# A change to a kernel

A Trainium2 kernel in raw Bass. Each change is traced through the code before it is run; then its result is given, and at the end why.

## The inputs

From the reference program:

~~~python
kernel_name = 'mk_adj_resnorm_d2_adj_r2_3d3980'
~~~

The reference program's inputs, by name, type and shape:

~~~text
x: float32 [64, 128, 128]
adj: float32 [128, 128]
L0_gnn_W: float32 [128, 384]
L1_gnn_Wg0: float32 [128, 128]
L1_gnn_bg0: float32 [128]
L1_gnn_Wg1: float32 [128, 128]
L1_gnn_bg1: float32 [128]
L1_gnn_Wih: float32 [4, 512, 128]
L1_gnn_Whh: float32 [4, 512, 128]
L1_gnn_bih: float32 [4, 512]
L1_gnn_bhh: float32 [4, 512]
~~~

## The kernel

This version passes the check below. Parts that the changes do not touch are left out, as marked.

~~~python
from contextlib import ExitStack
import concourse.bass as bass
from concourse import mybir
F32 = mybir.dt.float32
F32R = mybir.dt.float32r
BF16 = mybir.dt.bfloat16
ALU = mybir.AluOpType
ACT = mybir.ActivationFunctionType
AX = mybir.AxisListType
D = 128
HEADS = 4
HD = D // HEADS
GB = 4
GW = GB * D
EPS = 1e-5
MASKED = -1e30
ATTN_LAG = 4
UNROLL = 4
UB = 8
UW = UB * D
MAX_SKIP = 4
GATE_I, GATE_F, GATE_G, GATE_O = range(4)
BANK = ((4, 2, 6, 7), (3, 1, 5, 0))
def need(eng, sem, n):
    if isinstance(n, int) and n <= 0:
        return
    eng.wait_ge(sem, n)
def lstm_slots():
    slots = [(1, 0, 0), (1, 0, 1)]
    for p in range(2, MAX_SKIP + 1):
        slots += [(p, s, None) for s in range(p)]
    return slots
def slot_gates(step):
    return [GATE_I, GATE_G, GATE_O] if step == 0 else [GATE_I, GATE_G, GATE_F, GATE_O]
def adjacent_residual_kernel(nc, x_cols, x_rows, adj, adj_t, w_qkv, w_g0, b_g0, w_g1, b_g1,
# ... lines 36 to 40 left out
    with ExitStack() as top:
        def sb(name, shape, dt=F32, ctx=top):
            return ctx.enter_context(nc.sbuf_tensor(name, shape, dt))
        def sem(name):
            return top.enter_context(nc.semaphore(name))
        psum = top.enter_context(nc.psum_tensor("psum", [D, 8, GW], F32))
        def sems2(name):
            return [sem(f"{name}{c}") for c in range(2)]
# ... lines 49 to 57 left out
        zero = sb("zero", [D, 2 * GB])
        eps = sb("eps", [D, 2 * GB])
        minus_half = sb("minus_half", [D, 2 * GB])
        b_lstm = sb("b_lstm", [D, MAX_SKIP, 4])
        with ExitStack() as ctx:
            def s1(name, shape, dt=F32):
                return sb(name, shape, dt, ctx)
# ... lines 65 to 131 left out
            def holds(it, lag):
                return not isinstance(it, int) or 0 <= it - lag < groups
            def last_with_pv(it):
                return isinstance(it, int) and it == groups + 1
            def norms(it):
                return holds(it, 3) and not (isinstance(it, int) and it == groups + 2)
            def iterations(eng, body):
                begin = ATTN_LAG + 1
                turns = (groups - begin) // UNROLL
                for it in range(begin):
                    body(it, it % UNROLL)
                with eng.Fori(0, turns) as turn:
                    for it in range(begin, begin + UNROLL):
                        body(turn * UNROLL + it, it % UNROLL)
                for it in range(begin + turns * UNROLL, groups + ATTN_LAG):
                    body(it, it % UNROLL)
            def slot_dmas(it, j, lag):
                return (it - j) * 8 + 16 * ((j - lag) // 2)
            def cols(g, width=GW):
                return bass.ds(g * width, width)
            def phase1_sync(sp):
                def body(it, j):
                    fixed = isinstance(it, int)
                    used = it - 1 if fixed else sp.snap(it - 1)
                    passed = it - 3 if fixed else sp.snap(it - 3)
                    at, at2 = ((it - lag) * GW if fixed else sp.snap((it - lag) * GW) for lag in (0, 2))
                    if holds(it, 0):
                        need(sp, v_mm, used)
                        sp.dma_start(xt[:, j % 2], x_cols[:, bass.ds(at, GW)]).then_inc(xt_in[j % 2], 16)
                    if isinstance(it, int) and it == 0:
                        for dst, src in ((adjt_sb[:], adj_t), (adj_sb[:], adj), (ident[:], eye), (wg0[:], w_g0), (wg1[:], w_g1),
                                         (bg0[:], b_g0), (bg1[:], b_g1), (b_raw[:, 0], b_ih), (b_raw[:, 1], b_hh)):
                            sp.dma_start(dst, src).then_inc(consts_in, 16)
                    if isinstance(it, int) and 1 <= it <= 3:
                        if it == 3:
                            sp.dma_start(w_in1[:], w_ih[:, 0]).then_inc(w1_in, 16)
                        for n in (2 * it - 2, 2 * it - 1):
                            need(sp, w_split, n - 1)
                            src = (w_ih if n % 2 == 0 else w_hh)[:, 1 + n // 2]
                            sp.dma_start(w_raw[:, n % 2], src).then_inc(w_in[n % 2], 16)
                    if holds(it, 2):
                        need(sp, res_ready, passed)
                        sp.dma_start(xr[:, j % 2], x_rows[:, bass.ds(at2, GW)]).then_inc(xr_in[j % 2], 16)
                sp.dma_start(wq[:], w_qkv).then_inc(wq_in, 16)
                iterations(sp, body)
                for s in x1_kept:
                    sp.wait_ge(s, 16 * (groups // 2))
                sp.wait_ge(w1_in, 16)
            N_CONSTS = 9
            def phase1_tensor(pe):
                def transposes_of_p(it, j, b):
                    n = (it - 2) * GB + b
                    pe.wait_ge(exp_ready, n + 1)
                    need(pe, pt_ready, n - 1)
                    for h in range(HEADS):
                        mm = nc.tensor.transpose(psum[:, 5 + b % 2, h * D:(h + 1) * D],
                                                 pr[:, j % 2, b, h * D:(h + 1) * D], ident[:])
                    mm.then_inc(pt_mm, 1)
                def probs_times_v(it, j, b):
                    g = it - 2
                    n = g * GB + b
                    pe.wait_ge(pt_ready, n + 1)
                    if b == 0:
                        pe.wait_ge(v_ready, g + 1)
                        need(pe, *((ot_ready, g) if holds(it, 3) else (bias1_ready, 1)))
                    for h in range(HEADS):
                        mm = nc.tensor.matmul(psum[HD * h:HD * h + HD, 7, b * D:(b + 1) * D],
                                              v_sb[:, (j + 2) % 4, b * D + HD * h:b * D + HD * h + HD],
                                              pt[:, b % 2, h * D:(h + 1) * D], start=True, stop=True)
                    mm.then_inc(pv_mm, 1)
                def scores(it, j, b):
# ... lines 203 to 209 left out
                    nc.tensor.matmul(bank, ident_bf[:], mask_bf[:].rearrange("p h k -> p (h k)"),
                                     start=True, stop=False)
                    nc.tensor.matmul(bank, q_sb[:, (j + 1) % 2, b * D:(b + 1) * D],
                                     k_sb[(j + 1) % 2][:, :, b * D:(b + 1) * D],
                                     start=False, stop=True).then_inc(score_mm, 1)
                def attention_rows(it, j, drained):
# ... lines 216 to 219 left out
                    elif last_with_pv(it - 1):
                        pe.wait_ge(att_ready, g)
                    else:
                        pe.wait_ge(y1_ready, g)
                    for b in range(GB):
# ... lines 225 to 227 left out
                def first_layer_y(it, j):
                    g = it - 3
                    pe.wait_ge(x1_ready, g + 1)
                    if not norms(it):
                        pe.wait_ge(y1_ready, g)
                    else:
                        pe.wait_ge(att_ready, g + (2 if last_with_pv(it) else 1))
                    for b in range(GB):
                        mm = nc.tensor.matmul(psum[:, 0, b * D:(b + 1) * D], x1[:, (j + 1) % 2, b * D:(b + 1) * D],
                                              adjt_sb[:], start=True, stop=True)
                    mm.then_inc(y1_mm, 1)
                def first_layer_h(it, j, drained):
                    g = it - 3
                    pe.wait_ge(y1_ready, g + 1)
                    if holds(it, 4):
                        pe.wait_ge(y2_ready, it - 3)
                    elif not drained:
                        pe.wait_ge(k_ready, it + 1)
                    for b in range(GB):
                        mm = nc.tensor.matmul(psum[:, 1, b * D:(b + 1) * D], y1[:, (j + 1) % 2, b * D:(b + 1) * D],
                                              wg0[:], start=True, stop=True)
                    mm.then_inc(h1_mm, 1)
                def second_layer_y(it, j, drained):
                    g = it - 4
                    pe.wait_ge(h1_ready, g + 1)
                    if not drained:
                        pe.wait_ge(k_ready, it + 1)
                    for b in range(GB):
                        mm = nc.tensor.matmul(psum[:, 1, b * D:(b + 1) * D], h1[:, j % 2, b * D:(b + 1) * D],
                                              adjt_sb[:], start=True, stop=True)
                    mm.then_inc(y2_mm, 1)
                def second_layer_h(it, j, drained):
                    g = it - 4
                    pe.wait_ge(y2_ready, g + 1)
                    if drained:
                        need(pe, h2_added, g)
                    else:
                        pe.wait_ge(v_ready, it + 1)
                    nc.tensor.matmul(psum[:, 2, :], wg1[:], y2[:, j % 2, :], start=True, stop=True).then_inc(h2_mm, 1)
                def lstm_product(c, k, gate, bank_read, n):
                    pe.wait_ge(bank_read, n)
                    nc.tensor.matmul(psum[:, BANK[c][gate], :], w_in1[:, gate * D:(gate + 1) * D],
                                     h2_cols[:, cols(UB // GB * c + k)], start=True, stop=True).then_inc(gate_mm[c], 1)
                def body(it, j):
                    first, drained = isinstance(it, int) and it == 0, not holds(it, 0)
                    drained_late = isinstance(it, int) and it > groups + 1
                    if isinstance(it, int) and it > groups + 2:
                        return
                    if holds(it, 0):
                        pe.wait_ge(xt_in[j % 2], slot_dmas(it, j, 0) + 16)
                        need(pe, *((y1_ready, it - 3) if holds(it, 4) else (q_ready, it)))
                        nc.tensor.matmul(psum[:, 0, :], wq[:, 0:D], xt[:, j % 2, :],
                                         start=True, stop=True).then_inc(q_mm, 1)
                        need(pe, *((h1_added, it - 3) if holds(it, 4) else (k_ready, it)))
                        nc.tensor.matmul(psum[:, 1, :], wq[:, D:2 * D], xt[:, j % 2, :],
                                         start=True, stop=True).then_inc(k_mm, 1)
                        need(pe, *((h2_added, it - 4) if holds(it, 5) else (v_ready, it)))
                        for b in range(GB):
                            mm = nc.tensor.matmul(psum[:, 2, b * D:(b + 1) * D], xt[:, j % 2, b * D:(b + 1) * D],
# ... lines 287 to 316 left out
                    if last_with_pv(it):
                        pe.wait_ge(w1_in, 16)
                        pe.wait_ge(h2_ready, UB // GB + 1)
                        transposes_of_p(it, j, 3)
                        probs_times_v(it, j, 2)
                        probs_times_v(it, j, 3)
                        attention_rows(it + 1, j + 1, drained)
                        lstm_product(0, 0, GATE_I, shifted, groups * GB)
                    if last_with_pv(it):
                        lstm_product(0, 0, GATE_G, pt_ready, groups * GB)
# ... lines 327 to 335 left out
                    if drained_late:
                        lstm_product(1, 0, GATE_I, shifted, groups * GB)
                        lstm_product(1, 0, GATE_G, pt_ready, groups * GB)
                        first_layer_y(it, j)
                        second_layer_y(it, j, drained)
                        lstm_product(0, 1, GATE_I, gate_ready[0], 1)
                        first_layer_h(it, j, drained)
                        second_layer_h(it, j, drained)
# ... lines 344 to 352 left out
            def phase1_scalar(act):
                def exps(it, j, b):
                    n = (it - 1) * GB + b
                    act.wait_ge(shifted, n + 1)
                    need(act, pt_mm, n - 7)
                    need(act, den_ready, n - 7)
                    nc.scalar.activation(pr[:, (j + 1) % 2, b, :], sc[:, b % 2, :], ACT.Exp).then_inc(exp_ready, 1)
                def copies_of_pt(it, b):
                    n = (it - 2) * GB + b
                    act.wait_ge(pt_mm, n + 1)
                    need(act, pv_mm, n - 1)
                    nc.scalar.activation(pt[:, b % 2, :], psum[:, 5 + b % 2, :], ACT.Copy).then_inc(pt_ready, 1)
                def copy_of_y2(it, j):
                    act.wait_ge(y2_mm, it - 3)
                    nc.scalar.activation(y2[:, j % 2, :], psum[:, 1, :], ACT.Copy).then_inc(y2_ready, 1)
                def relu_of_h2(it, j):
                    act.wait_ge(h2_added, it - 3)
                    nc.scalar.activation(h2_cols[:, cols(it - 4)], h2a[:, j % 2, :], ACT.Relu).then_inc(h2_ready, 1)
                def store_x1(it, j):
                    act.wait_ge(x1_ready, it - 3)
                    act.dma_start(x1_rows[:, cols(it - 4)], x1[:, j % 2]).then_inc(x1_kept[j % 2], 16)
                def relu_of_h1(it, j):
                    act.wait_ge(h1_added, it - 2)
                    need(act, y2_mm, it - 4)
                    nc.scalar.activation(h1[:, (j + 1) % 2, :], h1a[:, (j + 1) % 2, :], ACT.Relu).then_inc(h1_ready, 1)
                def copy_of_ot(it, j):
                    act.wait_ge(pv_mm, (it - 1) * GB)
                    need(act, ot_rows, it - 3)
                    nc.scalar.activation(ot[:, j % 2, :], psum[:, 7, :], ACT.Copy).then_inc(ot_ready, 1)
                def body(it, j):
                    late = isinstance(it, int) and it >= groups + 2
                    if isinstance(it, int) and it == groups + 3:
                        copy_of_y2(it, j)
                        step_gate(act, 1, 0, 0, 2)
                        relu_of_h2(it, j)
                        return
                    if holds(it, 0):
                        need(act, score_mm, (it - 1) * GB)
# ... lines 391 to 394 left out
                        for h in range(HEADS):
                            ins = nc.scalar.activation(k_sb[j % 2][HD * h:HD * h + HD, h, :],
                                                       psum[HD * h:HD * h + HD, 1, :], ACT.Copy)
                        ins.then_inc(k_ready, 1)
                    if holds(it, 2):
                        copies_of_pt(it, 0)
# ... lines 401 to 412 left out
                    if holds(it, 3):
# ... lines 414 to 417 left out
                        for b in range(GB):
                            ins = nc.scalar.activation(x1[:, s3, b * D:(b + 1) * D], res[:, s3, b * D:(b + 1) * D],
                                                       ACT.Identity, bias=nmr[:, s3, b:b + 1], scale=rstd[:, s3, b:b + 1])
                        ins.then_inc(x1_ready, 1)
                    if holds(it, 2) and not last_with_pv(it):
                        copies_of_pt(it, 2)
# ... lines 424 to 459 left out
            def phase1_vector(dve):
# ... lines 461 to 464 left out
                for h in range(HEADS):
                    ins = nc.vector.tensor_scalar(mask_bf[:, h, :], adj_sb[:], 0.0, MASKED, ALU.is_equal, ALU.mult)
                ins.then_inc(mask_ready, 1)
                nc.vector.tensor_reduce(deg_col[:], adj_sb[:], AX.X, ALU.add).then_inc(setup_dve, 1)
                nc.vector.tensor_tensor(b_lstm[:], b_raw[:, 0], b_raw[:, 1], ALU.add)
                dve.wait_ge(setup_dve, 2)
                nc.vector.tensor_scalar(bias0[:], bg0[:], deg_col[:, 0:1], None, ALU.mult).then_inc(setup_dve, 1)
                dve.wait_ge(degree_mm, 1)
                nc.vector.tensor_scalar(bias1[:], psum[:, 7, 0:D], bg1[:, 0:1], None, ALU.mult).then_inc(bias1_ready, 1)
                dve.wait_ge(setup_dve, 3)
                dve.wait_ge(bias1_ready, 1)
                def max_of(it, j, b):
                    n = (it - 1) * GB + b
                    dve.wait_ge(score_mm, n + 1)
                    nc.vector.tensor_reduce(mx[:, b % 2, :], psum[:, 3 + b % 2, :].rearrange("p (h k) -> p h k", h=HEADS),
                                            AX.X, ALU.max).then_inc(max_ready, 1)
                def shift(it, j, b):
                    n = (it - 1) * GB + b
                    dve.wait_ge(max_ready, n + 1)
                    need(dve, exp_ready, n - 1)
                    nc.vector.tensor_tensor(sc[:, b % 2, :].rearrange("p (h k) -> p h k", h=HEADS),
                                            psum[:, 3 + b % 2, :].rearrange("p (h k) -> p h k", h=HEADS),
                                            mx[:, b % 2, :].unsqueeze(2).to_broadcast([D, HEADS, D]),
                                            ALU.subtract).then_inc(shifted, 1)
                def sums(it, j, b):
                    n = (it - 1) * GB + b
                    dve.wait_ge(exp_ready, n + 1)
                    nc.vector.tensor_reduce(den[:, (j + 3) % 4, b * HEADS:(b + 1) * HEADS],
                                            pr[:, (j + 1) % 2, b, :].rearrange("p (h k) -> p h k", h=HEADS),
                                            AX.X, ALU.add).then_inc(den_ready, 1)
                def add_h2_bias(it, j):
                    dve.wait_ge(h2_mm, it - 3)
                    need(dve, h2_ready, it - 4)
                    nc.vector.tensor_tensor(h2a[:, j % 2, :].rearrange("p (b t) -> p b t", b=GB),
                                            psum[:, 2, :].rearrange("p (b t) -> p b t", b=GB),
                                            bias1[:].unsqueeze(1).to_broadcast([D, GB, D]),
                                            ALU.add).then_inc(h2_added, 1)
                def scaled_attention(it, j):
                    g3 = it - 3
                    dve.wait_ge(den_ready, (g3 + 1) * GB)
                    nc.vector.reciprocal(rden[:], den[:, (j + 1) % 4, :]).then_inc(rden_ready, 1)
                    dve.wait_ge(rden_ready, g3 + 1)
                    dve.wait_ge(ot_rows, g3 + 1)
                    need(dve, res_ready, g3 - 1)
                    nc.vector.tensor_tensor(att[:, (j + 1) % 2, :].rearrange("p (a d) -> p a d", d=HD),
                                            psum[:, 0, :].rearrange("p (a d) -> p a d", d=HD),
                                            rden[:].unsqueeze(2).to_broadcast([D, GB * HEADS, HD]),
                                            ALU.mult).then_inc(att_ready, 1)
                def statistics(it, j):
                    dve.wait_ge(res_ready, it - 2)
                    for b in range(GB):
                        ins = nc.vector.bn_stats(st6[:, b, :], res[:, (j + 1) % 2, b * D:(b + 1) * D])
                    ins.then_inc(stats_ready, 1)
                def moments(it, j):
                    dve.wait_ge(stats_ready, it - 2)
                    nc.vector.tensor_copy(tick[:, 1:2], tick[:, 0:1])
                    for b in range(GB):
                        ins = nc.vector.bn_aggr(mv[:, (j + 1) % 2, b, :], st6[:, b, :])
                    ins.then_inc(moments_ready, 1)
                def body(it, j):
                    g3 = it - 3
                    if isinstance(it, int) and it == groups + 2:
                        step_cell(dve, 0, 0, 0)
                    if holds(it, 0):
                        dve.wait_ge(v_mm, it + 1)
                        need(dve, pv_mm, (it - 3) * GB)
                        nc.vector.tensor_copy(v_sb[:, j % 4, :], psum[:, 2, :]).then_inc(v_ready, 1)
                    if norms(it):
                        scaled_attention(it, j)
                    if holds(it, 1):
                        max_of(it, j, 0)
                        shift(it, j, 0)
                    if norms(it):
                        statistics(it, j)
                        moments(it, j)
                    if holds(it, 1):
                        max_of(it, j, 1)
                        shift(it, j, 1)
                        sums(it, j, 0)
                        max_of(it, j, 2)
                        sums(it, j, 1)
                        shift(it, j, 2)
                    if holds(it, 4) and norms(it):
                        add_h2_bias(it, j)
                    if last_with_pv(it):
                        scaled_attention(it + 1, j + 1)
                        statistics(it + 1, j + 1)
                        moments(it + 1, j + 1)
                    if holds(it, 1):
                        max_of(it, j, 3)
                        sums(it, j, 2)
                        shift(it, j, 3)
                    if holds(it, 3):
                        dve.wait_ge(h1_mm, g3 + 1)
                        need(dve, h1_ready, g3 - 1)
                        nc.vector.tensor_tensor(h1a[:, (j + 1) % 2, :].rearrange("p (b t) -> p b t", b=GB),
                                                psum[:, 1, :].rearrange("p (b t) -> p b t", b=GB),
                                                bias0[:].unsqueeze(1).to_broadcast([D, GB, D]),
                                                ALU.add).then_inc(h1_added, 1)
                    if holds(it, 4) and not norms(it):
                        add_h2_bias(it, j)
                    if isinstance(it, int) and it == groups + 2:
                        step_h(dve, 0, 0, 0)
                    if holds(it, 1):
                        sums(it, j, 3)
                iterations(dve, body)
            def phase1_gpsimd(pool):
                for k_slot in k_sb:
                    nc.gpsimd.memset(k_slot[:], 0.0).then_inc(k_zeroed, 1)
                nc.gpsimd.memset(minus_half[:], -0.5).then_inc(half_set, 1)
                nc.gpsimd.memset(eps[:], EPS).then_inc(half_set, 1)
                nc.gpsimd.memset(zero[:], 0.0).then_inc(half_set, 1)
                pool.wait_ge(half_set, 3)
                for n in range(6):
                    p, part = n // 2, n % 2
                    pool.wait_ge(w_in[n % 2], 16 * (n // 2 + 1))
                    nc.gpsimd.tensor_copy(w_hi[:, p, part, :], w_raw[:, n % 2, :]).then_inc(w_hi_done, 1)
                    pool.wait_ge(w_hi_done, n + 1)
                    nc.gpsimd.tensor_tensor(w_lo[:, p, part, :], w_raw[:, n % 2, :],
                                            w_hi[:, p, part, :].bitcast(F32), ALU.subtract).then_inc(w_split, 1)
                def norm(it, j):
                    g3 = it - 3
                    s3 = (j + 1) % 2
                    pool.wait_ge(att_ready, g3 + 1)
                    pool.wait_ge(xr_in[s3], slot_dmas(it, j, 3) + 16)
                    need(pool, x1_ready, g3 - 1)
                    nc.gpsimd.tensor_tensor(res[:, s3, :], att[:, s3, :], xr[:, s3, :], ALU.add).then_inc(res_ready, 1)
                    pool.wait_ge(moments_ready, g3 + 1)
                    nc.gpsimd.tensor_tensor(veps[:, s3, :], mv[:, s3, :, 1], eps[:, 0:GB], ALU.add).then_inc(veps_ready, 1)
                    nc.gpsimd.tensor_tensor(neg_mean[:], zero[:, 0:GB], mv[:, s3, :, 0], ALU.subtract).then_inc(neg_ready, 1)
                    pool.wait_ge(veps_ready, g3 + 1)
                    need(pool, x1_ready, g3 - 1)
                    nc.gpsimd.tensor_tensor(rstd[:, s3, :], veps[:, s3, :], minus_half[:, 0:GB], ALU.pow).then_inc(rstd_ready, 1)
                    pool.wait_ge(neg_ready, g3 + 1)
                    pool.wait_ge(rstd_ready, g3 + 1)
                    nc.gpsimd.tensor_tensor(nmr[:, s3, :], neg_mean[:], rstd[:, s3, :], ALU.mult).then_inc(shift_ready, 1)
                def body(it, j):
                    if norms(it):
                        norm(it, j)
                    if last_with_pv(it):
                        norm(it + 1, j + 1)
                iterations(pool, body)
        with ExitStack() as ctx:
            def s2(name, shape, dt=F32):
                return [sb(f"{name}{c}", shape, dt, ctx) for c in range(2)]
            h_all = s2("h_all", [D, UB, D])
            h_split = s2("h_split", [D, 2, UB, D], F32R)
            cell = s2("cell", [D, GW])
            tanh_c = s2("tanh_c", [D, GW])
            h_step = s2("h_step", [D, GW])
            h_step_split = s2("h_step_split", [D, 2, GW], F32R)
            ig = s2("ig", [D, GW])
            fc = s2("fc", [D, GW])
            res2 = s2("res2", [D, 2, GW])
            unit_stats = s2("unit_st6", [D, 2 * GB, 6])
            unit_moments = s2("unit_mv", [D, 2 * GB, 2])
            unit_veps = s2("unit_veps", [D, 2 * GB])
            unit_rstd = s2("unit_rstd", [D, 2 * GB])
            unit_neg_mean = s2("unit_neg_mean", [D, 2 * GB])
            unit_nmr = s2("unit_nmr", [D, 2 * GB])
            out_sb = s2("out_sb", [D, 2, GW])
            prod_ready, cell_ready, tanh_ready, h_ready, hi_ready, split_ready = (
                sems2("prod_ready"), sems2("cell_ready"), sems2("tanh_ready"), sems2("h_ready"),
                sems2("hi_ready"), sems2("split_ready"))
            veps2_ready, neg2_ready, shift2_ready = sems2("veps2_ready"), sems2("neg2_ready"), sems2("shift2_ready")
            rows_mm, res2_ready, stats2_ready, moments2_ready, rstd2_ready, out_ready, out_sent = (
                sems2("rows_mm"), sems2("res2_ready"), sems2("stats2_ready"), sems2("moments2_ready"),
                sems2("rstd2_ready"), sems2("out_ready"), sems2("out_sent"))
            n_slots = len(slots)
            gates_before = [sum(len(slot_gates(s)) for _, s, _ in slots[:k]) for k in range(n_slots + 1)]
            n_gates = gates_before[-1]
            splits = n_slots - 1
            prods_before = [sum(2 for _, s, _ in slots[:k] if s > 0) for k in range(n_slots + 1)]
            n_prods = prods_before[-1]
            def gate_user(k, gate):
                for kk in range(k - 1, -1, -1):
                    if gate in slot_gates(slots[kk][1]):
                        return gates_before[kk] + slot_gates(slots[kk][1]).index(gate) + 1
                return None
            def width(slot):
                p, _, half = slot
                return GW if half is not None else UB * (D // p)
            def in_windows(ap, p, s):
                return ap[..., s:D // p * p:p] if D % p else ap[..., s::p]
            def shaped(ap, slot):
                p, _, half = slot
                b = UB // 2 if half is not None else UB
                return ap[:, 0:width(slot)].rearrange("p (b w) -> p b w", b=b)
            def h_view(ap, slot):
                p, s, half = slot
                if half is not None:
                    return ap[:, half * UB // 2:(half + 1) * UB // 2, :]
                return ap[:, :, s:D // p * p - p + s + 1:p]
            def step_gate(act, c, i, k, m):
                p, s, _ = slots[k]
                gate = slot_gates(s)[m]
                n = width(slots[k])
                if k > 0 and m == 0:
                    act.wait_ge(cell_ready[c], i * n_slots + k)
                if k > 0 and gate == GATE_O:
                    act.wait_ge(h_ready[c], i * n_slots + k)
                act.wait_ge(gate_mm[c], i * n_gates + (gates_before[k] + m + 1))
                nc.scalar.activation(gates[c][:, gate, 0:n], psum[:, BANK[c][gate], 0:n],
                                     ACT.Tanh if gate == GATE_G else ACT.Sigmoid,
                                     bias=b_lstm[:, p - 1, gate:gate + 1]).then_inc(gate_ready[c], 1)
            def step_tanh(act, c, i, k):
                n = width(slots[k])
                act.wait_ge(cell_ready[c], i * n_slots + (k + 1))
                nc.scalar.activation(tanh_c[c][:, 0:n], cell[c][:, 0:n], ACT.Tanh).then_inc(tanh_ready[c], 1)
            def step_cell(dve, c, i, k):
# ... lines 675 to 677 left out
                if slots[k][1] == 0:
                    nc.vector.tensor_tensor(cell[c][:, 0:n], g_in[:, GATE_I], g_in[:, GATE_G],
                                            ALU.mult).then_inc(cell_ready[c], 1)
                else:
                    nc.vector.tensor_tensor(ig[c][:, 0:n], g_in[:, GATE_I], g_in[:, GATE_G],
                                            ALU.mult).then_inc(prod_ready[c], 1)
                    dve.wait_ge(gate_ready[c], i * n_gates + (gates_before[k] + 3))
                    nc.vector.tensor_tensor(fc[c][:, 0:n], g_in[:, GATE_F], cell[c][:, 0:n],
                                            ALU.mult).then_inc(prod_ready[c], 1)
                    dve.wait_ge(prod_ready[c], i * n_prods + prods_before[k + 1])
                    nc.vector.tensor_tensor(cell[c][:, 0:n], ig[c][:, 0:n], fc[c][:, 0:n],
                                            ALU.add).then_inc(cell_ready[c], 1)
            def step_h(dve, c, i, k):
                slot = slots[k]
                dve.wait_ge(tanh_ready[c], i * n_slots + (k + 1))
                dve.wait_ge(gate_ready[c], i * n_gates + gates_before[k + 1])
                if slot[1] == slot[0] - 1:
                    h32 = h_view(h_all[c], slot)
                    hi, lo = (h_view(h_split[c][:, x], slot) for x in range(2))
                else:
                    h32 = shaped(h_step[c], slot)
                    hi, lo = (shaped(h_step_split[c][:, x], slot) for x in range(2))
                nc.vector.tensor_tensor(h32, shaped(gates[c][:, GATE_O], slot), shaped(tanh_c[c], slot),
                                        ALU.mult).then_inc(h_ready[c], 1)
                if k < n_slots - 1:
                    dve.wait_ge(h_ready[c], i * n_slots + (k + 1))
                    nc.vector.tensor_copy(hi, h32).then_inc(hi_ready[c], 1)
                    dve.wait_ge(hi_ready[c], i * splits + (k + 1))
                    nc.vector.tensor_tensor(lo, h32, hi.bitcast(F32), ALU.subtract).then_inc(split_ready[c], 1)
            n_pairs = units // 2
            EARLY = 4
            def pairs(eng, body, tail):
                body(0, False)
                with eng.Fori(1, n_pairs) as i:
                    body(i, True)
                tail(n_pairs)
            def pair_cols(i, c, half):
                return bass.ds(i * (2 * UW) + (c * UW + half * GW), GW)
            def phase2_tensor(pe):
                def products(c, i, k, with_previous, part):
                    slot = slots[k]
                    p, s, half = slot
                    n = width(slot)
                    order = slot_gates(s)
                    if k == 0 and with_previous:
                        pe.wait_ge(gate_ready[c], i * n_gates)
                    def bank_free(gate):
                        last = gate_user(k, gate)
                        if last is not None:
                            pe.wait_ge(gate_ready[c], i * n_gates + last)
                        elif gate == GATE_F and with_previous:
                            pe.wait_ge(res2_ready[c], i * 2)
                    def product(gate, source, w_part, x_part, **flags):
                        bank = psum[:, BANK[c][gate], 0:n]
                        weights = (w_hi, w_lo)[w_part][:, p - 2, source, gate * D:(gate + 1) * D]
                        if source == 0:
                            return nc.tensor.matmul(shaped(bank, slot), weights, h_view(h_split[c][:, x_part], slot), **flags)
                        return nc.tensor.matmul(bank, weights, h_step_split[c][:, x_part, 0:n], **flags)
                    def input_products(gate):
                        bank_free(gate)
                        product(gate, 0, 0, 0, start=True, stop=False)
                        product(gate, 0, 1, 0, start=False, stop=False)
                        product(gate, 0, 0, 1, start=False, stop=False)
                    if part == "inputs":
                        for gate in (GATE_I, GATE_G, GATE_O):
                            input_products(gate)
                        return
                    if p == 1:
                        for gate in order:
                            bank_free(gate)
                            nc.tensor.matmul(psum[:, BANK[c][gate], 0:n], w_in1[:, gate * D:(gate + 1) * D],
                                             h2_cols[:, pair_cols(i, c, half)], start=True, stop=True).then_inc(gate_mm[c], 1)
                        return
                    source, opens = (1, False) if s > 0 else (0, True)
                    pe.wait_ge(hi_ready[c], i * splits + k)
                    for gate in order[:2]:
                        if opens:
                            bank_free(gate)
                        product(gate, source, 0, 0, start=opens, stop=False)
                        product(gate, source, 1, 0, start=False, stop=False)
                    if s > 0:
                        input_products(GATE_F)
                    pe.wait_ge(split_ready[c], i * splits + k)
                    for gate in order[:2]:
                        product(gate, source, 0, 1, start=False, stop=True).then_inc(gate_mm[c], 1)
                    for gate in order[2:]:
                        if opens:
                            bank_free(gate)
                        product(gate, source, 0, 0, start=opens, stop=False)
                        product(gate, source, 1, 0, start=False, stop=False)
                        product(gate, source, 0, 1, start=False, stop=True).then_inc(gate_mm[c], 1)
                def rows(c, i, half, bank):
                    if half == 0:
                        pe.wait_ge(h_ready[c], i * n_slots)
                        pe.wait_ge(gate_ready[c], i * n_gates)
                    elif bank == GATE_F:
                        pe.wait_ge(res2_ready[c], i * 2 - 1)
                    for b in range(GB):
                        mm = nc.tensor.transpose(psum[:, BANK[c][bank], b * D:(b + 1) * D],
                                                 h_all[c][:, half * GB + b, :], ident[:])
                    mm.then_inc(rows_mm[c], 1)
                def body(i, with_previous):
                    for k in range(n_slots):
                        for c in range(2):
                            if slots[k][1] > 0 and not (c == 0 and slots[k][1] == 1 and k > EARLY):
                                products(c, i, k, with_previous, "inputs")
                            if with_previous or (k > 0 and (k, c) != (1, 0)):
                                products(c, i, k, with_previous, "rest")
                            if c == 0 and k >= EARLY and slots[k][1] == 0:
                                products(0, i, k + 1, with_previous, "inputs")
                            if with_previous and k < 2:
                                rows(c, i, k, GATE_F)
                def tail(i):
                    for c in range(2):
                        rows(c, i, 0, GATE_F)
                        rows(c, i, 1, GATE_I)
                pairs(pe, body, tail)
            def phase2_scalar(act):
                def normalized(c, i, batches):
                    if batches[0] == 0:
                        act.wait_ge(shift2_ready[c], i)
                    for b in batches:
                        at = slice(b % GB * D, (b % GB + 1) * D)
                        ins = nc.scalar.activation(out_sb[c][:, b // GB, at], res2[c][:, b // GB, at], ACT.Identity,
                                                   bias=unit_nmr[c][:, b:b + 1], scale=unit_rstd[c][:, b:b + 1])
                    if batches[-1] == UB - 1:
                        ins.then_inc(out_ready[c], 1)
                def body(i, with_previous):
                    for k, slot in enumerate(slots):
                        if k == 2 and not with_previous:
                            phase1_over(act)
                        for c in range(2):
                            if not with_previous and (k, c) == (0, 0):
                                continue
                            for m in range(len(slot_gates(slot[1]))):
                                if k > 0 or with_previous:
                                    step_gate(act, c, i, k, m)
                            step_tanh(act, c, i, k)
                            if with_previous and 5 <= k < 9:
                                normalized(c, i, range(2 * (k - 5), 2 * (k - 5) + 2))
                    if with_previous:
                        for c in range(2):
                            act.wait_ge(out_sent[c], i * 16)
                def tail(i):
                    for c in range(2):
                        normalized(c, i, range(UB))
                pairs(act, body, tail)
            def phase2_vector(dve):
                def residual(c, i, half, bank):
                    dve.wait_ge(rows_mm[c], i * 2 - 1 + half)
                    nc.vector.tensor_tensor(res2[c][:, half, :], psum[:, BANK[c][bank], :],
                                            x1_rows[:, pair_cols(i - 1, c, half)], ALU.add).then_inc(res2_ready[c], 1)
                def statistics(c, i, half):
                    dve.wait_ge(res2_ready[c], i * 2 - 1 + half)
                    for b in range(half * GB, (half + 1) * GB):
                        ins = nc.vector.bn_stats(unit_stats[c][:, b, :], res2[c][:, half, b % GB * D:(b % GB + 1) * D])
                    ins.then_inc(stats2_ready[c], 1)
                def moments(c, i):
                    dve.wait_ge(stats2_ready[c], i * 2)
                    nc.vector.tensor_copy(tick[:, 1:2], tick[:, 0:1])
                    for b in range(UB):
                        ins = nc.vector.bn_aggr(unit_moments[c][:, b, :], unit_stats[c][:, b, :])
                    ins.then_inc(moments2_ready[c], 1)
                def body(i, with_previous):
                    for k in range(n_slots):
                        if k == 2 and not with_previous:
                            phase1_over(dve)
                        for c in range(2):
                            if not with_previous and (k, c) == (0, 0):
                                continue
                            step_cell(dve, c, i, k)
                            if with_previous:
                                if k < 2:
                                    residual(c, i, k, GATE_F)
                                elif k < 4:
                                    statistics(c, i, k - 2)
                                elif k == 4:
                                    moments(c, i)
                            step_h(dve, c, i, k)
                    if with_previous:
                        for c in range(2):
                            dve.wait_ge(out_ready[c], i)
                def tail(i):
                    for c in range(2):
                        residual(c, i, 0, GATE_F)
                        residual(c, i, 1, GATE_I)
                        statistics(c, i, 0)
                        statistics(c, i, 1)
                        moments(c, i)
                pairs(dve, body, tail)
            def phase2_gpsimd(pool):
                with pool.Fori(1, n_pairs + 1) as i:
                    for c in range(2):
                        pool.wait_ge(moments2_ready[c], i)
                        nc.gpsimd.tensor_tensor(unit_veps[c][:], unit_moments[c][:, :, 1], eps[:], ALU.add).then_inc(veps2_ready[c], 1)
                        nc.gpsimd.tensor_tensor(unit_neg_mean[c][:], zero[:], unit_moments[c][:, :, 0], ALU.subtract).then_inc(neg2_ready[c], 1)
                        pool.wait_ge(veps2_ready[c], i)
                        nc.gpsimd.tensor_tensor(unit_rstd[c][:], unit_veps[c][:], minus_half[:], ALU.pow).then_inc(rstd2_ready[c], 1)
                        pool.wait_ge(neg2_ready[c], i)
                        pool.wait_ge(rstd2_ready[c], i)
                        nc.gpsimd.tensor_tensor(unit_nmr[c][:], unit_neg_mean[c][:], unit_rstd[c][:], ALU.mult).then_inc(shift2_ready[c], 1)
            def phase2_sync(sp):
                with sp.Fori(0, n_pairs) as i:
                    for c in range(2):
                        at = sp.snap(i * (2 * UW) + c * UW)
                        sp.wait_ge(out_ready[c], i + 1)
                        sp.dma_start(out[:, bass.ds(at, UW)],
                                     out_sb[c][:].rearrange("p a b -> p (a b)")).then_inc(out_sent[c], 16)
                for c in range(2):
                    sp.wait_ge(out_sent[c], 16 * n_pairs)
        def phase1_over(eng):
            eng.wait_ge(h2_ready, groups)
            for kept in x1_kept:
                eng.wait_ge(kept, 16 * (groups // 2))
        with nc.Block() as block:
            @block.sync
            def _(sp):
                phase1_sync(sp)
                phase2_sync(sp)
            @block.tensor
            def _(pe):
                phase1_tensor(pe)
                phase2_tensor(pe)
            @block.scalar
            def _(act):
                phase1_scalar(act)
                phase2_scalar(act)
            @block.vector
            def _(dve):
                phase1_vector(dve)
                phase2_vector(dve)
            @block.gpsimd
            def _(pool):
                phase1_gpsimd(pool)
                phase2_gpsimd(pool)
def kernel(x, adj, L0_gnn_W, L1_gnn_Wg0, L1_gnn_bg0, L1_gnn_Wg1, L1_gnn_bg1,
           L1_gnn_Wih, L1_gnn_Whh, L1_gnn_bih, L1_gnn_bhh):
    import numpy as np
    import concourse.bacc as bacc
    from concourse.bass_utils import run_bass_kernel_spmd
    x, adj = np.asarray(x), np.asarray(adj)
    batches, nodes, feats = x.shape
    arrays = {
        "x_cols": x.transpose(2, 0, 1).reshape(feats, batches * nodes),
        "x_rows": x.transpose(1, 0, 2).reshape(nodes, batches * feats),
        "adj": adj,
        "adj_t": adj.T,
        "w_qkv": np.asarray(L0_gnn_W),
        "w_g0": np.asarray(L1_gnn_Wg0),
        "b_g0": np.broadcast_to(np.asarray(L1_gnn_bg0)[None, :], (nodes, feats)),
        "w_g1": np.asarray(L1_gnn_Wg1),
        "b_g1": np.asarray(L1_gnn_bg1)[:, None],
        "w_ih": np.asarray(L1_gnn_Wih).transpose(2, 0, 1),
        "w_hh": np.asarray(L1_gnn_Whh).transpose(2, 0, 1),
        "b_ih": np.asarray(L1_gnn_bih).reshape(-1, 4, feats).transpose(2, 0, 1),
# ... lines 933 to 937 left out
    args = [nc.dram_tensor(name, a.shape, mybir.dt.from_np(a.dtype), kind="ExternalInput").ap()
            for name, a in arrays.items()]
    out = nc.dram_tensor("out", (nodes, batches * feats), F32, kind="ExternalOutput").ap()
    adjacent_residual_kernel(nc, *args, out)
    result = run_bass_kernel_spmd(nc, [arrays], core_ids=[0])
    rows = result.results[0]["out"]
    return rows.reshape(nodes, batches, feats).transpose(1, 0, 2)
~~~

## The check

Each version is built for the chip and then run in the instruction-level simulator with its race detector on. The run must end, and the outputs must be finite and agree with the reference within bounds. A version can fail by a data race, a semaphore race, a deadlock, NaN or inf, wrong values, a read of memory that it has not written, or a refusal by the build. The simulator fills memory that was never written with NaN and refuses most reads of bytes that still belong to an earlier tile.

## Change 1, to the kernel above

~~~diff
--- before.py
+++ after.py
@@ -793,15 +793,12 @@
                         rows(c, i, 1, GATE_I)
                 pairs(pe, body, tail)
             def phase2_scalar(act):
-                def normalized(c, i, batches):
-                    if batches[0] == 0:
-                        act.wait_ge(shift2_ready[c], i)
+                def normalized(c, batches):
                     for b in batches:
                         at = slice(b % GB * D, (b % GB + 1) * D)
                         ins = nc.scalar.activation(out_sb[c][:, b // GB, at], res2[c][:, b // GB, at], ACT.Identity,
                                                    bias=unit_nmr[c][:, b:b + 1], scale=unit_rstd[c][:, b:b + 1])
-                    if batches[-1] == UB - 1:
-                        ins.then_inc(out_ready[c], 1)
+                    return ins
                 def body(i, with_previous):
                     for k, slot in enumerate(slots):
                         if k == 2 and not with_previous:
@@ -814,13 +811,20 @@
                                     step_gate(act, c, i, k, m)
                             step_tanh(act, c, i, k)
                             if with_previous and 5 <= k < 9:
-                                normalized(c, i, range(2 * (k - 5), 2 * (k - 5) + 2))
+                                if k == 5:
+                                    act.wait_ge(shift2_ready[c], i)
+                                ins = normalized(c, range(2 * (k - 5), 2 * (k - 5) + 2))
+                                if k == 8:
+                                    ins.then_inc(out_ready[c], 1)
                     if with_previous:
                         for c in range(2):
                             act.wait_ge(out_sent[c], i * 16)
                 def tail(i):
                     for c in range(2):
-                        normalized(c, i, range(UB))
+                        for half in range(2):
+                            act.wait_ge(shift2_ready[c], i + half)
+                            last = (c, half) == (1, 1)
+                            normalized(c, range(half * GB, half * GB + (2 if last else GB))).then_inc(out_ready[c], 1)
                 pairs(act, body, tail)
             def phase2_vector(dve):
                 def residual(c, i, half, bank):
@@ -832,10 +836,10 @@
                     for b in range(half * GB, (half + 1) * GB):
                         ins = nc.vector.bn_stats(unit_stats[c][:, b, :], res2[c][:, half, b % GB * D:(b % GB + 1) * D])
                     ins.then_inc(stats2_ready[c], 1)
-                def moments(c, i):
-                    dve.wait_ge(stats2_ready[c], i * 2)
+                def moments(c, n_stats, batches):
+                    dve.wait_ge(stats2_ready[c], n_stats)
                     nc.vector.tensor_copy(tick[:, 1:2], tick[:, 0:1])
-                    for b in range(UB):
+                    for b in batches:
                         ins = nc.vector.bn_aggr(unit_moments[c][:, b, :], unit_stats[c][:, b, :])
                     ins.then_inc(moments2_ready[c], 1)
                 def body(i, with_previous):
@@ -852,39 +856,55 @@
                                 elif k < 4:
                                     statistics(c, i, k - 2)
                                 elif k == 4:
-                                    moments(c, i)
+                                    moments(c, i * 2, range(UB))
                             step_h(dve, c, i, k)
                     if with_previous:
                         for c in range(2):
                             dve.wait_ge(out_ready[c], i)
                 def tail(i):
                     for c in range(2):
-                        residual(c, i, 0, GATE_F)
-                        residual(c, i, 1, GATE_I)
-                        statistics(c, i, 0)
-                        statistics(c, i, 1)
-                        moments(c, i)
+                        for half, bank in enumerate((GATE_F, GATE_I)):
+                            residual(c, i, half, bank)
+                            statistics(c, i, half)
+                            moments(c, i * 2 - 1 + half, range(half * GB, (half + 1) * GB))
+                    dve.wait_ge(shift2_ready[1], i + 1)
+                    for b in (UB - 2, UB - 1):
+                        at = slice(b % GB * D, (b % GB + 1) * D)
+                        ins = nc.vector.tensor_scalar(out_sb[1][:, 1, at], res2[1][:, 1, at], unit_rstd[1][:, b:b + 1],
+                                                      unit_nmr[1][:, b:b + 1], ALU.mult, ALU.add)
+                    ins.then_inc(out_ready[1], 1)
                 pairs(dve, body, tail)
             def phase2_gpsimd(pool):
-                with pool.Fori(1, n_pairs + 1) as i:
+                def scales(c, at, n):
+                    pool.wait_ge(moments2_ready[c], n)
+                    nc.gpsimd.tensor_tensor(unit_veps[c][:, at], unit_moments[c][:, at, 1], eps[:, at], ALU.add).then_inc(veps2_ready[c], 1)
+                    nc.gpsimd.tensor_tensor(unit_neg_mean[c][:, at], zero[:, at], unit_moments[c][:, at, 0],
+                                            ALU.subtract).then_inc(neg2_ready[c], 1)
+                    pool.wait_ge(veps2_ready[c], n)
+                    nc.gpsimd.tensor_tensor(unit_rstd[c][:, at], unit_veps[c][:, at], minus_half[:, at], ALU.pow).then_inc(rstd2_ready[c], 1)
+                    pool.wait_ge(neg2_ready[c], n)
+                    pool.wait_ge(rstd2_ready[c], n)
+                    nc.gpsimd.tensor_tensor(unit_nmr[c][:, at], unit_neg_mean[c][:, at], unit_rstd[c][:, at],
+                                            ALU.mult).then_inc(shift2_ready[c], 1)
+                with pool.Fori(1, n_pairs) as i:
                     for c in range(2):
-                        pool.wait_ge(moments2_ready[c], i)
-                        nc.gpsimd.tensor_tensor(unit_veps[c][:], unit_moments[c][:, :, 1], eps[:], ALU.add).then_inc(veps2_ready[c], 1)
-                        nc.gpsimd.tensor_tensor(unit_neg_mean[c][:], zero[:], unit_moments[c][:, :, 0], ALU.subtract).then_inc(neg2_ready[c], 1)
-                        pool.wait_ge(veps2_ready[c], i)
-                        nc.gpsimd.tensor_tensor(unit_rstd[c][:], unit_veps[c][:], minus_half[:], ALU.pow).then_inc(rstd2_ready[c], 1)
-                        pool.wait_ge(neg2_ready[c], i)
-                        pool.wait_ge(rstd2_ready[c], i)
-                        nc.gpsimd.tensor_tensor(unit_nmr[c][:], unit_neg_mean[c][:], unit_rstd[c][:], ALU.mult).then_inc(shift2_ready[c], 1)
+                        scales(c, slice(0, UB), i)
+                for c in range(2):
+                    for half in range(2):
+                        scales(c, slice(half * GB, (half + 1) * GB), n_pairs + half)
             def phase2_sync(sp):
-                with sp.Fori(0, n_pairs) as i:
+                with sp.Fori(0, n_pairs - 1) as i:
                     for c in range(2):
                         at = sp.snap(i * (2 * UW) + c * UW)
                         sp.wait_ge(out_ready[c], i + 1)
                         sp.dma_start(out[:, bass.ds(at, UW)],
                                      out_sb[c][:].rearrange("p a b -> p (a b)")).then_inc(out_sent[c], 16)
                 for c in range(2):
-                    sp.wait_ge(out_sent[c], 16 * n_pairs)
+                    for half in range(2):
+                        sp.wait_ge(out_ready[c], n_pairs + half + (1 if (c, half) == (1, 1) else 0))
+                        sp.dma_start(out[:, pair_cols(n_pairs - 1, c, half)], out_sb[c][:, half]).then_inc(out_sent[c], 16)
+                for c in range(2):
+                    sp.wait_ge(out_sent[c], 16 * (n_pairs + 1))
         def phase1_over(eng):
             eng.wait_ge(h2_ready, groups)
             for kept in x1_kept:
~~~

### Trace

**Step 1. The hunks, in order.**
- `normalized` loses its wait and increment and returns its last instruction. It reads `res2`, `unit_nmr`, `unit_rstd` and writes `out_sb`.
- The scalar `body` waits on `shift2_ready[c]` at k = 5 and increments `out_ready[c]` at k = 8.
- The scalar `tail` works in halves: two waits and two `out_ready[c]` increments per c. For (1,1) it covers two batches only.
- `moments` takes a threshold and a batch range. The vector `body` passes `i * 2, range(UB)`.
- The vector `tail` goes half by half, then DVE writes `out_sb[1][:, 1, 256:512]` and increments `out_ready[1]`.
- gpsimd gets `scales` over a slice. The loop ends one trip earlier, then four half calls follow.
- sync loops to `n_pairs - 1`, then sends four half stores. The final wait becomes `16 * (n_pairs + 1)`.

**Step 2. Do the scalar steady-state counts still agree?** `slots` has 2 + 2 + 3 + 4 = 11 entries, so k runs 0..10. k = 5, 6, 7, 8 normalize batches 0-1, 2-3, 4-5, 6-7. The wait at k = 5 and the increment at k = 8 match the old conditions `batches[0] == 0` and `batches[-1] == UB - 1`. After body(i), `out_ready[c]` is i. The last body has i = N - 1, with N for `n_pairs`, and leaves N - 1. Unchanged.

**Step 3. Statistics and moments in the tail.** On entry `stats2_ready[c]` is 2(N - 1) = 2N - 2 and `moments2_ready[c]` is N - 1. Half 0: the residual waits `rows_mm` at 2N - 1, statistics waits `res2_ready` at 2N - 1, and moments waits `stats2_ready` at 2N - 1. Half 1 uses 2N for each. `moments2_ready[c]` becomes N, then N + 1. PE transposes half 0 into GATE_F and half 1 into GATE_I without waiting on `res2_ready`, so interleaving the DVE work makes no cycle.

**Step 4. gpsimd counts.** The loop covers i = 1..N - 1, one increment per trip. The half calls use n = N and N + 1 for `moments2_ready`, `veps2_ready`, `neg2_ready`, `rstd2_ready` and `shift2_ready`, and each producer increments once per call. `eps`, `zero` and `minus_half` are `[D, 2 * GB]` = 8 wide, so slices 0:4 and 4:8 are in bounds. Half 0 reads moments 0..3 while DVE may write moments 4..7, which are disjoint bytes. Pool's previous reads of the moments precede the tail writes, through `shift2_ready`, ACT's `out_ready` and DVE's body-end wait. That closes the moments.

**Step 5. Operands of the new `tensor_scalar`.** It takes one SBUF tensor plus two `[P,1]` scalars, both F32. The Trainium skill's VectorE page requires two pointer scalars to share a dtype, and they do. `mult` by rstd then `add` nmr equals ACT's scale and bias. `shift2_ready[1] >= N + 1` orders the Pool writes of `unit_rstd` and `unit_nmr`. `res2[1]` half 1 was written before the `res2_ready` wait in `statistics`. The inputs are closed.

**Step 6. Who else touches the bytes DVE writes?** `out_sb[1]` is read whole by the sync store of pair N - 2, issued after `out_ready[1] >= N - 1` (loop index N - 2). Its completion raises `out_sent[1]` to 16(N - 1). Does DVE see that value? The waiters on `out_sent` are `act.wait_ge(out_sent[c], i * 16)` at the end of the scalar body and the last sync lines. DVE's body ends with `dve.wait_ge(out_ready[c], i)`, which only says ACT finished filling the buffer. It says nothing about the store having read it.

**Step 7. Could the order reach DVE transitively?** The new write waits `shift2_ready[1] >= N + 1`. Pool raises it after `moments2_ready[1]`, which is DVE's own count. DVE's tail statistics need `rows_mm[1]` from PE. PE's tail rows wait `h_ready[1]` at N·11 (DVE) and `gate_ready[1]` at N·`n_gates` (ACT). ACT's last gate is issued at k = 10, c = 1, before ACT reaches its `out_sent` waits. In the tail, ACT's only signal after those waits is `out_ready`, and the DVE tail never waits on it. Some middle lines of `phase2_tensor` and `step_cell` are left out, but the printed `rows` and tails carry this chain. No path joins store completion to the DVE write.

**Step 8. Is the old ACT write to the same bytes ordered?** ACT wrote batches 6 and 7 of pair N - 2 at k = 8, and DVE's `out_ready[1] >= N - 1` wait covers that write. So the open pair is exactly: DMA read of `out_sb[1][:, 1, 256:512]` against DVE write of it. The Trainium skill's DMA page makes the full completion semaphore the evidence that a DMA is done, and DVE never consults it. The store was issued about two slots earlier, so values may well be intact, but the accesses are unordered.

**Step 9. Thresholds of `out_ready[1]`.** Entry value is N - 1. ACT adds one for (1,0) and one for (1,1); DVE adds one. Sync waits N for (1,0) and N + 2 for (1,1). The N + 2 wait needs all three increments, so it is sound. The N wait can be met by ACT's (1,0) increment or by DVE's: DVE waits for Pool only, not for ACT's first half. If ACT lags in the c = 0 activations, DVE's increment releases the store of half 0 before ACT has written it. This is a second fault: a wait that different increments can meet. For c = 0 only ACT increments, with thresholds N and N + 1, which is sound.

**Step 10. Remaining sync lines.** Stores per c: N - 1 whole plus 2 halves, so `out_sent[c]` ends at 16(N + 1), matching the final wait. The two half stores share a semaphore, but only the total is awaited. `pair_cols(N - 1, c, half)` gives (N - 1)·2048 + c·1024 + half·512, the right columns. ACT's last `out_sent[1]` wait is another victim of step 9: the early release could issue a store whose completions help fill that count. There is no deadlock, since every threshold is reached.

**Step 11. Weighing.** Arithmetic and counts would give right values on a usual schedule. Two ordering faults remain. The missing order between the pair N - 2 store's read and the DVE write exists on every schedule and is met at DVE's first `tensor_scalar`. The ambiguous `out_ready[1] >= N` wait involves DVE's increment, which comes after those writes. The forecast is a data race on `out_sb[1]`, with the semaphore race as the close alternative.

Verdict before the run: it fails with a data race (chance of passing: 13 in 100).

### Result

The version failed with a data race.

~~~text
RaceCondition: Single-core race (core 0)
WRITE(out_sb1) without proper synchronization with prior op READ(out_sb1) that updates out_sent1 to 48, but this WRITE only waited on out_sent1 >= 32. The prior op is SDMA packets on HWDGE queue of SP (qSPDynamicHW) engines 0,1,2,3,4,5,6,7,8,9,10,11,12,13,14,15 (#54 on engine 0).
Prior Instruction I-185 :  SP DMACopy out=[dt.float32@out_set:R[SP_tmp_183][[8192, 128], [1, 1024]], R64[SP_bcreg1_lo:SP_bcreg1_hi]] in=[dt.float32@out_sb1_set:[[1024, 128], [1, 1024]], R64[SP_bcreg1_lo:SP_bcreg1_hi]] queue=qSPDynamicHW mode=Copy oob_is_err=True cce_op=AluOpType.bypass single_packet=False ant_dge_precooked=True  update:S[out_sent1]+=16
Current Instruction I-5486 : DVE TensorScalarPtr wait:S[shift2_ready1]>=5 out=[dt.float32@out_sb1_set+768:[[1024, 128], [1, 128]]] in=[dt.float32@res21_set+768:[[1024, 128], [1, 128]], dt.float32@unit_rstd1_set+6:[[8, 128], [1, 1]], dt.float32@unit_nmr1_set+6:[[8, 128], [1, 1]]] op0=AluOpType.mult reverse0=False op1=AluOpType.add reverse1=False apply_transpose=False is_tensor_scalar_addr=False is_scalar_tensor_tensor=False is_tensor_tensor_scan=False negate_second_output=False 
~~~

## Trying a fix

Step 6 found it: `I-185` is the store whose completion takes `out_sent1` to 48; `I-5486`, the DVE `tensor_scalar`, inherits only 32. A DVE wait for ACT's (1,0) `out_ready[1]` increment supplies 48 and also cures step 9's ambiguous wait.

~~~diff
--- before.py
+++ after.py
@@ -868,4 +868,5 @@
                             statistics(c, i, half)
                             moments(c, i * 2 - 1 + half, range(half * GB, (half + 1) * GB))
+                    dve.wait_ge(out_ready[1], i)
                     dve.wait_ge(shift2_ready[1], i + 1)
                     for b in (UB - 2, UB - 1):
~~~

ACT raises `out_ready[1]` to N = 4 only after its own `out_sent[1]` wait for 48, so DVE inherits that order. DVE's increment now follows ACT's (1,0) increment, so sync's wait for N has one meaning, and ACT's (1,1) increment follows in ACT's order. ACT's (1,0) half needs nothing DVE issues after the new wait, so no cycle arises. The remaining risk is a fault elsewhere in the split tail that this one hid. Chance of passing: 90 in 100.

The patched version passed the check.

The run confirms that the patched version passes; it was not run on a chip. The one wait cures the race and gives sync's wait for N one meaning, but no run tested that second effect alone. It gives up an overlap: DVE's last two batches now wait for ACT's c = 0 tail and its (1,0) half, more order than the store alone needs. They may still overlap ACT's (1,1) batches. The printed lines show no other place to mend.

## Why change 1 failed

The deciding rule is the Trainium skill's DMA page: only the full completion increment shows that a DMA is finished. Before the change only ACT wrote `out_sb`, and its own body-end wait on `out_sent` protected it. A chip has no such order either, so a late store could send the last pair's values in the previous pair's columns (not run).

The trace in hindsight. The forecast was right, and steps 6 and 7 decided it.

Step 9 holds, though it leaves out that SP first waits for `out_ready[0]` at 4 and 5. If DVE's increment comes before ACT finishes the c = 1, half 0 activations, SP can issue the (1,0) store once ACT has finished c = 0, before that half is fully written. The message does not report this ambiguous wait. The patched version lacks it, since DVE increments `out_ready[1]` only after ACT's (1,0) increment.

Step 10 is false in "ACT's last `out_sent[1]` wait is another victim of step 9". The `out_ready[0]` waits at 4 and 5 put the (1,0) store after ACT's wait for 48.

Step 7 is false in saying that middle lines of `phase2_tensor` are left out: that function is printed whole, and only three lines of `step_cell` are missing from the chain. The message's `>= 32` settles the doubt over those.

To carry over. When a second engine starts writing part of an output buffer that DMAs read, give that engine its own path to the earlier store's full completion count; a "buffer filled" semaphore does not show that the store has read it. If it also increments the first writer's semaphore, check which increments can meet each intermediate threshold.
